# A change to a kernel

A Trainium2 kernel in raw Bass. Each change is traced through the code before it is run; then its result is given, and at the end why.

## The inputs

The reference program's inputs, by name, type and shape:

~~~text
L0_attn_hidden_states: float32 [2, 4096, 256]
L0_attn_W_in: float32 [256, 1288]
L0_attn_conv_w: float32 [768, 4]
L0_attn_conv_b: float32 [768]
L0_attn_dt_bias: float32 [8]
L0_attn_A_log: float32 [8]
L0_attn_D: float32 [8]
L0_attn_rms_w: float32 [512]
L0_attn_W_out: float32 [512, 256]
L0_attn_ln_g: float32 [256]
L0_attn_ln_b: float32 [256]
L0_ffn_weight: float32 [256, 256]
L0_ffn_aux_weight1: float32 [256, 256]
L0_ffn_aux_weight2: float32 [256, 256]
L0_ffn_bias: float32 [256]
~~~

## The kernel

This version passes the check below. Parts that the changes do not touch are left out, as marked.

~~~python
from contextlib import ExitStack
import numpy as np
import concourse.bass as bass
from concourse import mybir
F32 = mybir.dt.float32
F32R = mybir.dt.float32r
ALU = mybir.AluOpType
ACT = mybir.ActivationFunctionType
AXIS = mybir.AxisListType
P = 128
D = 256
DI = 512
H = 8
HD = DI // H
NS = 128
CONV = DI + 2 * NS
TAPS = 4
KD = D // P
KI = DI // P
CT = CONV // P
NG = CT // 2
Q = 2
HALO = TAPS - 1
PH = HALO + P
EPS = 1e-5
BIG = -1e30
BUF = 3
FB = D + H
ZC, CC, FC = 0, DI, DI + CONV
WC = FC + FB
GH = 4
GROUPS = Q * H // GH
LO = 32
HALF = P // 2
LOG_TERMS = 6
SOFT_STEPS = LOG_TERMS + 5
def log1p_coefficients():
    w = (1 - np.cos(np.pi * (np.arange(64) + 0.5) / 64)) / 18
    s = np.sqrt(w)
    fit = np.polynomial.Chebyshev.fit(w, 2 * np.arctanh(s) / s, LOG_TERMS - 1, domain=[0, 1 / 9])
    return [float(c) for c in fit.convert(kind=np.polynomial.Polynomial).coef]
def program(nc, x, w_in, conv_w, conv_b, dt_bias, a_log, d_skip, rms_w, w_out, ln_g, ln_b,
# ... lines 43 to 47 left out
    with ExitStack() as ctx:
        def sb(name, shape, dt=F32):
            return ctx.enter_context(nc.sbuf_tensor(name, shape, dt))
        def sem(name):
            return ctx.enter_context(nc.semaphore(name))
        def sems(name, n):
            return [sem(f"{name}{i}") for i in range(n)]
        ring0, ring1, e_bank0, e_bank1, xt_bank, bg_bank, yoff_bank, yd_bank = [
            ctx.enter_context(nc.psum_tensor(n, [P, 512], F32))
            for n in ("ring0", "ring1", "e_bank0", "e_bank1", "xt_bank", "bg_bank", "yoff_bank", "yd_bank")]
        e_bank = [e_bank0, e_bank1]
        nw = KD * (DI + CONV + H)
        lay1 = sb("lay1", [P, 2 * Q * H * P])
        lay2 = sb("lay2", [P, 4 * Q * DI])
        win = lay1[:, 0:nw].rearrange("p (k n) -> p k n", k=KD)
        wh = sb("wh", [P, KD, WC], F32R)
        wl = sb("wl", [P, KD, WC], F32R)
        nf = KD * D
        nsel = 2 * H * P
        f1s = lay1[:, nw:nw + nf].rearrange("p (k n) -> p k n", k=KD)
        f2s = lay1[:, nw + nf:nw + 2 * nf].rearrange("p (k n) -> p k n", k=KD)
        sel = lay2[:, 0:nsel].rearrange("p (j t) -> p j t", t=P)
        mask = lay2[:, nsel:nsel + 4 * P].rearrange("p (j t) -> p j t", t=P)
        f3s = lay2[:, nsel + 4 * P:nsel + 4 * P + nf].rearrange("p (k n) -> p k n", k=KD)
        f23 = lay2[:, nsel + 4 * P + nf:nsel + 4 * P + 2 * nf].rearrange("p (k n) -> p k n", k=KD)
        at_g = nsel + 4 * P + 2 * nf
        sel_g = lay2[:, at_g:at_g + GROUPS * P].rearrange("p (g t) -> p g t", t=P)
        brow = sb("brow", [P, FB])
        bias_r = sb("bias_r", [P, FB], F32R)
        ones_r = sb("ones_r", [P, P], F32R)
# ... lines 78 to 81 left out
        a_neg = sb("a_neg", [P, Q * H])
# ... lines 83 to 85 left out
        ident = sb("ident", [P, P])
        ones = sb("ones", [P, P])
        upto = sb("upto", [P, P])
        after = sb("after", [P, P])
        minus_r = sb("minus_r", [P, GROUPS, GH, P], F32R)
        sel_r = sb("sel_r", [P, GROUPS, P], F32R)
        own = sb("own", [P, GH])
        nhalf = sb("nhalf", [P, 2])
        xin = sb("xin", [P, BUF, Q, D])
# ... lines 95 to 98 left out
        dts = sb("dts", [P, BUF, Q * H])
# ... lines 100 to 117 left out
        a_wide = sb("a_wide", [P, P])
        w16 = sb("w16", [P, Q * H])
        rows = sb("rows", [P, P], F32R)
        spread = sb("spread", [P, GH, P], F32R)
        xsb = sb("xsb", [P, Q, DI])
        xdt = sb("xdt", [P, Q, DI])
        xw = sb("xw", [P, Q, DI])
        xd = sb("xd", [P, Q, DI])
        btg = sb("btg", [P, Q, 2 * P])
        mm = lay1[:, 0:Q * H * P].rearrange("p (q h t) -> p q h t", q=Q, h=H)
# ... lines 128 to 142 left out
        s_gp = sem("s_gp")
        s_const = sem("s_const")
        s_high = sem("s_high")
        s_sel = sem("s_sel")
# ... lines 147 to 163 left out
        a_done, res_chain, res_done = map(sem, ("a_done", "res_chain", "res_done"))
        sums_in_psum, sums_read, rows_done, spread_done, w16_done, total_done = map(
            sem, ("sums_in_psum", "sums_read", "rows_done", "spread_done", "w16_done", "total_done"))
        (xt2_in_psum, xsb_done, xdt_done, xw_done, xd_done, sdec_done, bg_in_psum, bg_read, yoff_in_psum, t1_done,
         t2_done, st_in_psum, state_done, yd_in_psum, y_done, yg_done, ss_done, sse_done, rr_done, yt_in_psum, yts_done,
         o_in_psum, h_done, st2_done, mv2_done, ve2_done, rs2_done, shift2_done, hn_done, hg_done, out_done) = (
            sems(n, Q) for n in (
                "xt2_in_psum", "xsb_done", "xdt_done", "xw_done", "xd_done", "sdec_done", "bg_in_psum", "bg_read",
                "yoff_in_psum", "t1_done", "t2_done", "st_in_psum", "state_done", "yd_in_psum", "y_done", "yg_done",
                "ss_done", "sse_done", "rr_done", "yt_in_psum", "yts_done", "o_in_psum", "h_done", "st2_done",
                "mv2_done", "ve2_done", "rs2_done", "shift2_done", "hn_done", "hg_done", "out_done"))
        e_in_psum, e_done, m_done = ([sems(f"{n}{q}_", 2) for q in range(Q)] for n in ("e_in_psum", "e_done", "m_done"))
        def begun(step):
            return not isinstance(step, int) or step >= 0
        def apart(eng):
            eng.sem_inc(s_apart, 1)
        def live(step):
            return not isinstance(step, int) or 0 <= step < steps
        def before(k, q):
            return (k, 0) if q else (k - 1, 1)
        first, last = BUF, (steps - 2) // BUF * BUF
        def passes(eng, one_pass):
            for k in range(-2, first):
                one_pass(k, k % BUF)
            with eng.Fori(first // BUF, last // BUF) as i:
                for b in range(BUF):
                    one_pass(i * BUF + b, b)
            for k in range(last, steps + 2):
                one_pass(k, k % BUF)
        def conv_bank(ct):
            return (ring0, ring0, ring1, ring1, ring0, ring1)[ct][:, 0:Q * PH].rearrange("p (q t) -> p q t", q=Q)
        def heads(ap):
            return ap.rearrange("p (h c) -> p h c", h=H)
        def per_head(ap):
            return ap.unsqueeze(2).to_broadcast([P, H, HD])
        def count16(k, b):
            if isinstance(k, int):
                return 16 * (k // BUF + 1)
            return (k - b) // BUF * 16 + 16
        block = ctx.enter_context(nc.Block())
        @block.sync
        def _(sp):
            for b in range(BUF):
                sp.sem_inc(stored[b], 16)
            def load(step, b, rows_at):
                sp.dma_start(xin[:, b], x_t[rows_at, :, :]).then_inc(x_loaded[b], 16)
            for j in range(BUF):
                load(j, j, slice(j * P, (j + 1) * P))
            loads = [
                (win[:, :, :], w_in.rearrange("(k p) n -> p k n", p=P)),
                (f1s[:, :, :], f1t.rearrange("(k p) n -> p k n", p=P)),
                (f2s[:, :, :], f2t.rearrange("(k p) n -> p k n", p=P)),
                (f3s[:, :, :], f3.rearrange("(k p) n -> p k n", p=P)),
                (wo[:, :, :], w_out.rearrange("(k p) n -> p k n", p=P)),
                (rmsw[:, :], rms_w), (cw[:, :, :], conv_w.rearrange("(k p) n -> p k n", p=P)), (cb[:, :], conv_b),
                (a_neg[:, 0:H], a_log.partition_broadcast(P)),
                (a_neg[:, H:2 * H], a_log.partition_broadcast(P)), (d_bc[:, :], d_skip.partition_broadcast(P)),
                (lng[:, :], ln_g.partition_broadcast(P)), (lnb[:, :], ln_b.partition_broadcast(P)),
            ]
            for dst, src in loads:
                sp.dma_start(dst, src).then_inc(s_load, 16)
            sp.wait_ge(s_gp, 1)
            for row in (0, LO):
                sp.dma_start(brow[row:row + 1, 0:D], f_bias.rearrange("(a n) -> a n", a=1)).then_inc(s_load, 16)
                sp.dma_start(brow[row:row + 1, D:FB], dt_bias.rearrange("(a n) -> a n", a=1)).then_inc(s_load, 16)
            def rows_of(step):
                return slice(step * P, (step + 1) * P) if isinstance(step, int) else bass.ds(step * P, P)
            def one_pass(k, b, loads_on=True):
                b1 = (b + 1) % BUF
                if live(k + 1) and loads_on and live(k + 1 + BUF):
                    sp.wait_ge(res_done, k + 2)
                    load(k + 1 + BUF, b1, rows_of(k + 1 + BUF))
                if live(k - 1):
                    sp.wait_ge(out_done[0], k)
                    sp.wait_ge(out_done[1], k)
                    bo = (b - 1) % BUF
                    sp.dma_start(out_t[rows_of(k - 1), :, :], obuf[:, bo]).then_inc(stored[bo], 16)
            stop = (steps - 1 - BUF) // BUF * BUF
            for k in range(-2, first):
                one_pass(k, k % BUF)
            with sp.Fori(first // BUF, stop // BUF) as i:
                for b in range(BUF):
                    one_pass(i * BUF + b, b)
            for k in range(stop, steps + 1):
                one_pass(k, k % BUF)
            for b in range(BUF):
                sp.wait_ge(stored[b], 16 + 16 * len(range(b, steps, BUF)))
        n_loads = 13 + 4
        @block.gpsimd
        def _(pool):
            g = nc.gpsimd
            g.memset(brow[:, :], 0.0).then_inc(s_gp, 1)
            g.memset(ident[:, :], 0.0).then_inc(s_gp, 1)
            g.memset(ones[:, :], 1.0).then_inc(s_gp, 1)
            g.memset(mask[:, :, :], 0.0).then_inc(s_gp, 1)
            g.memset(sel[:, :, :], 0.0).then_inc(s_gp, 1)
            g.memset(nhalf[:, :], -0.5).then_inc(s_gp, 1)
            g.memset(a_wide[:, :], 0.0).then_inc(s_gp, 1)
            g.memset(state[:, :, :], 0.0).then_inc(s_gp, 1)
            g.memset(xhl[:, 0, :, :, :, 0:HALO].bitcast(F32), 0.0).then_inc(halo_done, 1)
            pool.wait_ge(s_gp, 8)
            g.affine_select(out=ident[:, :], in_=ident[:, :], compare_op=ALU.not_equal, fill=1.0, base=0,
                            pattern=[[-1, P]], channel_multiplier=1).then_inc(s_gp, 1)
            g.affine_select(out=upto[:, :], in_=ones[:, :], compare_op=ALU.is_ge, fill=0.0, base=0,
                            pattern=[[1, P]], channel_multiplier=-1).then_inc(s_gp, 1)
            g.affine_select(out=after[:, :], in_=ones[:, :], compare_op=ALU.is_gt, fill=0.0, base=0,
                            pattern=[[-1, P]], channel_multiplier=1).then_inc(s_gp, 1)
            g.affine_select(out=mask[:, 0], in_=mask[:, 0], compare_op=ALU.is_ge, fill=BIG, base=0,
                            pattern=[[1, P]], channel_multiplier=-1).then_inc(s_gp, 1)
            g.affine_select(out=mask[:, 1], in_=mask[:, 1], compare_op=ALU.is_ge, fill=BIG, base=HALF,
                            pattern=[[1, P]], channel_multiplier=-1).then_inc(s_gp, 1)
            g.affine_select(out=mask[:, 2], in_=mask[:, 2], compare_op=ALU.not_equal, fill=1.0, base=-HALF,
                            pattern=[[-1, P]], channel_multiplier=1).then_inc(s_gp, 1)
            g.affine_select(out=sel[:, :, :], in_=sel[:, :, :], compare_op=ALU.not_equal, fill=1.0, base=0,
                            pattern=[[-1, Q * H], [0, P]], channel_multiplier=1).then_inc(s_gp, 1)
            pool.wait_ge(s_gp, 15)
            g.affine_select(out=sel[:, :, :], in_=sel[:, :, :], compare_op=ALU.not_equal, fill=1.0, base=-LO,
                            pattern=[[-1, Q * H], [0, P]], channel_multiplier=1).then_inc(s_const, 1)
            pool.wait_ge(s_load, 16 * n_loads)
            pool.wait_ge(s_split, 1)
            def layer_norm_scale(k):
                pool.wait_ge(mv1_done, k + 1)
                apart(pool)
                g.tensor_scalar(ve1[:, :], mv1[:, :, 1], EPS, 1.0, ALU.add, ALU.mult).then_inc(ve1_done, 1)
                pool.wait_ge(ve1_done, k + 1)
                g.tensor_tensor(rs1[:, :], ve1[:, :], nhalf[:, :], ALU.pow).then_inc(rs1_done, 1)
            def halo(k, b):
                if not isinstance(k, int) or k > 0:
                    pool.wait_ge(xl_done, k)
                    apart(pool)
                    last_columns = xhl[:, (b - 1) % BUF].rearrange("p a k q t -> p (a k q) t")[:, :, P:PH]
                    g.tensor_copy(xhl[:, b].rearrange("p a k q t -> p (a k q) t")[:, :, 0:HALO], last_columns)\
                        .then_inc(halo_done, 1)
            def residual(k, b):
                pool.wait_ge(f_read[0], k + 1)
                pool.wait_ge(f_read[1], k + 1)
                if begun(k - BUF):
                    pool.wait_ge(out_done[0], k - BUF + 1)
                    pool.wait_ge(out_done[1], k - BUF + 1)
                g.tensor_tensor(res[:, b], xin[:, b], ft[:, :, :], ALU.add).then_inc(res_chain, 1)
            def residual_bias(k, b):
                pool.wait_ge(res_chain, k + 1)
                g.tensor_tensor(res[:, b], res[:, b], lnb[:, :].unsqueeze(1).to_broadcast([P, Q, D]), ALU.add)\
                    .then_inc(res_done, 1)
            def state_weights(k, b):
                pool.wait_ge(sums_read, k + 1)
                if begun(k - 1):
                    pool.wait_ge(xw_done[0], k)
                    pool.wait_ge(xw_done[1], k)
                g.tensor_tensor(w16[:, :], dts[:, b], exs[:, b, Q * H:2 * Q * H], ALU.mult).then_inc(w16_done, 1)
                g.tensor_tensor(exs[:, b, 2 * Q * H:3 * Q * H], exs[:, b, 0:Q * H], exs[:, b, Q * H:2 * Q * H], ALU.mult)\
                    .then_inc(total_done, 1)
            def spread_rows(k):
                pool.wait_ge(rows_done, k + 1)
                if begun(k - 1):
                    pool.wait_ge(e_in_psum[1][0], k)
                    pool.wait_ge(e_in_psum[1][1], k)
                n = LO + Q * H
                shape = [n, GH, P]
                g.tensor_tensor(spread[0:n], rows[0:n, :].bitcast(F32).unsqueeze(1).to_broadcast(shape),
                                own[0:n, :].unsqueeze(2).to_broadcast(shape), ALU.mult).then_inc(spread_done, 1)
            def scale_x(k, q):
                pool.wait_ge(xsb_done[q], k + 1)
                pool.wait_ge(w16_done, k + 1)
                g.tensor_tensor(heads(xw[:, q]), heads(xsb[:, q]), per_head(w16[:, q * H:(q + 1) * H]), ALU.mult)\
                    .then_inc(xw_done[q], 1)
            def x_times_dt(k, b, q):
                pool.wait_ge(xsb_done[q], k + 1)
                if begun(k - 1):
                    pool.wait_ge(yd_in_psum[q], k)
                g.tensor_tensor(heads(xdt[:, q]), heads(xsb[:, q]), per_head(dts[:, b, q * H:(q + 1) * H]), ALU.mult)\
                    .then_inc(xdt_done[q], 1)
            def decay_state(k, b, q):
                if begun(k - 1):
                    pool.wait_ge(state_done[q], k)
                pool.wait_ge(total_done, k + 1)
                g.tensor_tensor(heads(sdec[:, q]), heads(state[:, q]),
                                per_head(exs[:, b, 2 * Q * H + q * H:2 * Q * H + (q + 1) * H]), ALU.mult)\
                    .then_inc(sdec_done[q], 1)
            def skip_x(k, q):
                pool.wait_ge(xsb_done[q], k + 1)
                if begun(k - 1):
                    pool.wait_ge(t2_done[q], k)
                g.tensor_tensor(heads(xd[:, q]), heads(xsb[:, q]), per_head(d_bc[:, :]), ALU.mult)\
                    .then_inc(xd_done[q], 1)
            def add_skip(k, q):
                pool.wait_ge(t1_done[q], k + 1)
                pool.wait_ge(xd_done[q], k + 1)
                g.tensor_tensor(t2[:, q], t1[:, q], xd[:, q], ALU.add).then_inc(t2_done[q], 1)
            def rms_scale(k, q):
                pool.wait_ge(ss_done[q], k + 1)
                apart(pool)
                g.tensor_scalar(sse[:, q:q + 1], ss[:, q:q + 1], 1.0 / DI, EPS, ALU.mult, ALU.add).then_inc(sse_done[q], 1)
                pool.wait_ge(sse_done[q], k + 1)
                g.tensor_tensor(rr[:, q:q + 1], sse[:, q:q + 1], nhalf[:, 0:1], ALU.pow).then_inc(rr_done[q], 1)
# ... lines 359 to 369 left out
            def output(k, b, q):
                pool.wait_ge(hn_done[q], k + 1)
                pool.wait_ge(stored[b], count16(k, b))
                g.tensor_tensor(obuf[:, b, q], hh[:, q], lng[:, :], ALU.mult).then_inc(hg_done[q], 1)
                pool.wait_ge(hg_done[q], k + 1)
                g.tensor_tensor(obuf[:, b, q], obuf[:, b, q], res[:, b, q], ALU.add).then_inc(out_done[q], 1)
            def one_pass(k, b):
# ... lines 377 to 397 left out
                    layer_norm_scale(k + 2)
                if live(k):
                    scale_x(k, 0)
                    x_times_dt(k, b, 0)
                if live(k - 1):
                    rms_scale(k - 1, 1)
                if live(k):
# ... lines 405 to 409 left out
                if live(k):
                    skip_x(k, 1)
                    add_skip(k, 1)
                    x_times_dt(k, b, 1)
            passes(pool, one_pass)
        @block.vector
        def _(dve):
            v = nc.vector
            dve.wait_ge(s_load, 16 * n_loads)
            dve.wait_ge(s_an, 1)
            v.tensor_scalar(a_neg[:, :], a_neg[:, :], -1.0, None, ALU.mult).then_inc(s_split, 1)
            parts = [(win[:, :, 0:DI], ZC, DI, 1.0), (win[:, :, DI:DI + CONV], CC, CONV, 1.0),
                     (win[:, :, DI + CONV:DI + CONV + H], FC + D, H, 1.0)]
            for src, at, n, scale in (parts[0], parts[2]):
                v.tensor_scalar(wh[:, :, at:at + n], src, scale, None, ALU.mult).then_inc(s_high, 1)
            v.tensor_copy(bias_r[:, :], brow[:, :]).then_inc(s_high, 1)
            dve.wait_ge(s_const, 1)
            low, high = slice(0, HALF), slice(HALF, P)
            v.tensor_scalar(minus_r[low, :, :, :], sel[low, :, :].rearrange("p (g j) t -> p g j t", j=GH), -1.0, None, ALU.mult)
            v.tensor_copy(minus_r[high, :, :, :].rearrange("p g j t -> p (g j) t"),
                          mask[high, 1].unsqueeze(1).to_broadcast([HALF, Q * H, P]))
            v.tensor_copy(rows[low, :], a_wide[low, :])
            v.tensor_copy(rows[high, :], mask[high, 2])
            v.tensor_reduce(sel_g[:, :, :], sel[:, :, :].rearrange("p (g j) t -> p g t j", j=GH), AXIS.X, ALU.add)
            v.tensor_reduce(own[:, :], sel[:, :, 0].rearrange("p (g j) -> p j g", j=GH), AXIS.X, ALU.add).then_inc(s_sel, 1)
            v.tensor_copy(ones_r[:, :], ones[:, :])
            v.tensor_copy(spread[low, :, :], a_wide[low, :].unsqueeze(1).to_broadcast([HALF, GH, P]))
            v.tensor_copy(spread[high, :, :], mask[high, 0].unsqueeze(1).to_broadcast([HALF, GH, P]))
            dve.wait_ge(s_high, 4)
            dve.wait_ge(s_sel, 1)
            v.tensor_copy(sel_r[low, :, :], sel_g[low, :, :])
            v.tensor_copy(sel_r[high, :, :], ident[high, :].unsqueeze(1).to_broadcast([HALF, GROUPS, P]))
            for src, at, n, scale in parts:
                for kd in range(KD):
                    v.scalar_tensor_tensor(out=wl[:, kd, at:at + n], in0=src[:, kd], scalar=scale,
# ... lines 445 to 453 left out
            def norm_stats(k, b):
                dve.wait_ge(x_loaded[b], count16(k, b))
                if begun(k - 1):
                    dve.wait_ge(mv1_done, k)
                for q in range(Q):
                    last = v.bn_stats(st1[:, q], xin[:, b, q])
                last.then_inc(st1_done, 1)
            def norm_mean_var(k):
                dve.wait_ge(st1_done, k + 1)
                if begun(k - 1):
                    dve.wait_ge(xn_done, k)
                apart(dve)
                for q in range(Q):
                    last = v.bn_aggr(mv1[:, q], st1[:, q])
                last.then_inc(mv1_done, 1)
            def norm_apply(k, b):
                if begun(k - BUF):
                    dve.wait_ge(h_done[1], k - BUF + 1)
                dve.wait_ge(rs1_done, k + 1)
                for q in range(Q):
                    last = v.tensor_scalar(xn[:, b, q], xin[:, b, q], mv1[:, q, 0:1], rs1[:, q:q + 1],
                                           ALU.subtract, ALU.mult)
                last.then_inc(xn_done, 1)
            def low_part(k, b):
                dve.wait_ge(xh_done, k + 1)
                high, low = (xhl[:, b, a, :, :, HALO:PH].rearrange("p k q t -> p (k q) t") for a in (0, 1))
                v.tensor_tensor(low, ring1[:, :].rearrange("p (j t) -> p j t", t=P), high.bitcast(F32), ALU.subtract)\
                    .then_inc(xl_done, 1)
            def tap(k, ct, t):
                if t == 0:
                    dve.wait_ge(u_done[ct], k + 1)
                else:
                    dve.wait_ge(tap_done[ct], HALO * k + t)
                v.scalar_tensor_tensor(out=u[:, ct], in0=conv_bank(ct)[:, :, t:t + P], scalar=cw[:, ct, t:t + 1],
                                       in1=u[:, ct], op0=ALU.mult, op1=ALU.add).then_inc(tap_done[ct], 1)
            def softplus(k, b, i):
# ... lines 490 to 514 left out
                                                 in1=relu[:, :, :].rearrange("p q h -> p (q h)"),
                                                 op0=ALU.mult, op1=ALU.add)
                else:
                    twice = [P, 2, Q * H]
                    wide = a_wide[:, 0:2 * LO].rearrange("p (r n) -> p r n", r=2)[:, :, 0:Q * H]
                    v.tensor_tensor(wide, dts[:, b].unsqueeze(1).to_broadcast(twice),
                                    a_neg[:, :].unsqueeze(1).to_broadcast(twice), ALU.mult).then_inc(a_done, 1)
                    return
                ins.then_inc(soft, 1)
            def low_rows(k):
                dve.wait_ge(sums_read, k + 1)
                v.tensor_tensor(rows[LO:LO + Q * H, :], bg_bank[LO:LO + Q * H, 64:64 + P],
                                rows[LO:LO + Q * H, :].bitcast(F32), ALU.subtract).then_inc(rows_done, 1)
            def weigh(k, q, half):
                dve.wait_ge(e_done[q][half], k + 1)
                dve.wait_ge(bg_read[q], k + 1)
                if begun(k - 1):
                    dve.wait_ge(yd_in_psum[q], k)
                hs = slice(4 * half, 4 * half + 4)
                v.tensor_tensor(mm[:, q, hs], e_bank[half][:, :].rearrange("p (j t) -> p j t", t=P),
                                btg[:, q, P:2 * P].unsqueeze(1).to_broadcast([P, 4, P]), ALU.mult).then_inc(m_done[q][half], 1)
            def scale_off(k, b, q):
                dve.wait_ge(yoff_in_psum[q], k + 1)
                v.tensor_tensor(heads(t1[:, q]), heads(yoff_bank[:, :]), per_head(exs[:, b, q * H:(q + 1) * H]), ALU.mult)\
                    .then_inc(t1_done[q], 1)
            def new_state(k, q):
                dve.wait_ge(st_in_psum[q], k + 1)
                dve.wait_ge(sdec_done[q], k + 1)
                v.tensor_tensor(state[:, q], xt_bank[:, :], sdec[:, q], ALU.add).then_inc(state_done[q], 1)
            def add_diag(k, q):
                dve.wait_ge(yd_in_psum[q], k + 1)
                dve.wait_ge(t2_done[q], k + 1)
                v.tensor_tensor(yd_bank[:, :], yd_bank[:, :], t2[:, q], ALU.add).then_inc(y_done[q], 1)
            def apply_gate(k, b, q):
                dve.wait_ge(y_done[q], k + 1)
                v.tensor_tensor(yg[:, q], yd_bank[:, :], gate[:, b, q], ALU.mult).then_inc(yg_done[q], 1)
            def last_h(k, b, q):
                if begun(k - 1):
                    dve.wait_ge(hg_done[q], k)
                dve.wait_ge(o_in_psum[q], k + 1)
                dve.wait_ge(rr_done[q], k + 1)
                v.scalar_tensor_tensor(out=hh[:, q], in0=yoff_bank[:, 0:D], scalar=rr[:, q:q + 1], in1=xn[:, b, q],
                                       op0=ALU.mult, op1=ALU.add).then_inc(h_done[q], 1)
            def last_stats(k, q):
                dve.wait_ge(h_done[q], k + 1)
                if begun(k - 1):
                    dve.wait_ge(mv2_done[q], k)
                v.bn_stats(st2[:, q], hh[:, q]).then_inc(st2_done[q], 1)
            def last_mean_var(k, q):
                dve.wait_ge(st2_done[q], k + 1)
                if begun(k - 1):
                    dve.wait_ge(shift2_done[q], k)
                apart(dve)
                v.bn_aggr(mv2[:, q], st2[:, q]).then_inc(mv2_done[q], 1)
# ... lines 569 to 649 left out
        def _(act):
# ... lines 651 to 661 left out
            def high_part(k, b):
                act.wait_ge(xt_in_psum, k + 1)
                s.activation(xhl[:, b, 0, :, :, HALO:PH].rearrange("p k q t -> p (k q) t"),
                             ring1[:, :].rearrange("p (j t) -> p j t", t=P), ACT.Copy).then_inc(xh_done, 1)
# ... lines 666 to 674 left out
            def conv_in(k, ct):
                act.wait_ge(c_in_psum[ct], k + 1)
                if begun(k - 1):
                    act.wait_ge(xs_done[ct // 2], k)
                s.activation(u[:, ct], conv_bank(ct)[:, :, HALO:PH], ACT.Identity, bias=cb[:, ct:ct + 1],
                             scale=cw[:, ct, HALO:TAPS]).then_inc(u_done[ct], 1)
            def softplus_exp(k):
                act.wait_ge(f_read[0], k + 1)
                act.wait_ge(f_read[1], k + 1)
                s.activation(ee[:, :], vabs[:, :, :].rearrange("p q h -> p (q h)"), ACT.Exp, scale=-1.0)\
                    .then_inc(ee_done, 1)
            def conv_silu(k, b, c):
                act.wait_ge(tap_done[2 * c], HALO * (k + 1))
                act.wait_ge(tap_done[2 * c + 1], HALO * (k + 1))
                part = slice(2 * c, 2 * c + 2)
                s.activation(xs[:, b, part], u[:, part], ACT.Silu).then_inc(xs_done[c], 1)
            def z_silu(k, b, q):
                act.wait_ge(z_in_psum[q], k + 1)
                bank = (ring1, ring0)[q]
                s.activation(gate[:, b, q], bank[:, :], ACT.Silu).then_inc(gate_done[q], 1)
            def sums(k, b):
                act.wait_ge(sums_in_psum, k + 1)
                if begun(k - 1):
                    act.wait_ge(e_in_psum[1][0], k)
                    act.wait_ge(e_in_psum[1][1], k)
                    act.wait_ge(spread_done, k)
                s.activation(exs[:, b, 0:2 * Q * H], bg_bank[:, 0:2 * Q * H], ACT.Exp)
                s.activation(rows[0:LO + Q * H, :], bg_bank[0:LO + Q * H, 64:64 + P], ACT.Copy).then_inc(sums_read, 1)
            def x_tokens(k, q):
                act.wait_ge(xt2_in_psum[q], k + 1)
                s.activation(xsb[:, q], xt_bank[:, :], ACT.Copy).then_inc(xsb_done[q], 1)
            def b_and_g(k, q):
                if begun(k - 1):
                    act.wait_ge(st_in_psum[q], k)
                    act.wait_ge(m_done[q][0], k)
                    act.wait_ge(m_done[q][1], k)
                act.wait_ge(bg_in_psum[q], k + 1)
                s.activation(btg[:, q], bg_bank[:, 0:2 * P], ACT.Copy).then_inc(bg_read[q], 1)
            def decay(k, q, half):
                act.wait_ge(e_in_psum[q][half], k + 1)
                s.activation(e_bank[half][:, :], e_bank[half][:, :], ACT.Exp).then_inc(e_done[q][half], 1)
            def last_apply(k, q):
                act.wait_ge(h_done[q], k + 1)
                act.wait_ge(st2_done[q], k + 1)
                act.wait_ge(shift2_done[q], k + 1)
                s.activation(hh[:, q], hh[:, q], ACT.Identity, bias=shift2[:, q:q + 1], scale=rs2[:, q:q + 1])\
                    .then_inc(hn_done[q], 1)
            def square(k, q):
                act.wait_ge(yg_done[q], k + 1)
                s.activation(junk[:, q], yg[:, q], ACT.Square, accum_out=ss[:, q:q + 1]).then_inc(ss_done[q], 1)
            def y_channels(k, q):
                act.wait_ge(yt_in_psum[q], k + 1)
                s.activation(yts[:, q].rearrange("p k t -> p (k t)"), yd_bank[:, :], ACT.Copy).then_inc(yts_done[q], 1)
            def one_pass(k, b):
                b1, b2 = (b + 1) % BUF, (b + 2) % BUF
# ... lines 730 to 739 left out
                if live(k):
                    decay(k, 0, 0)
                    x_tokens(k, 0)
                    b_and_g(k, 0)
                if live(k + 1):
                    conv_in(k + 1, 1)
                if live(k):
# ... lines 747 to 755 left out
                    conv_in(k + 1, 5)
                if live(k):
                    x_tokens(k, 1)
                if live(k + 1):
                    conv_silu(k + 1, b1, 0)
                if live(k):
                    b_and_g(k, 1)
# ... lines 763 to 783 left out
        def _(pe):
# ... lines 785 to 796 left out
            def transpose_x(k, b):
                pe.wait_ge(xn_done, k + 1)
                if begun(k - 1):
                    pe.wait_ge(tap_done[5], HALO * k)
                for kd in range(KD):
                    for q in range(Q):
                        at = (kd * Q + q) * P
                        last = tr(ring1[:, at:at + P], xn[:, b, q, kd * P:(kd + 1) * P], ident[:, :])
                last.then_inc(xt_in_psum, 1)
            def split_products(out, pairs, first=True):
                n = len(pairs)
                for i, (a, c) in enumerate(pairs):
                    last = mul(out, a, c, start=first and i == 0, stop=i == n - 1)
                return last
# ... lines 811 to 863 left out
            def x_tokens(k, b, q):
                pe.wait_ge(xs_done[0], k + 1)
                pe.wait_ge(xs_done[1], k + 1)
                if begun(k - 1):
                    pe.wait_ge(state_done[q], k)
                elif q == 1:
                    pe.wait_ge(xsb_done[0], k + 1)
                for ct in range(KI):
                    last = tr(xt_bank[:, ct * P:(ct + 1) * P], xs[:, b, ct, q], ident[:, :])
                last.then_inc(xt2_in_psum[q], 1)
            def b_and_g(k, b, q):
                if q == 0:
                    pe.wait_ge(rows_done, k + 1)
                else:
                    pe.wait_ge(bg_read[0], k + 1)
                pe.wait_ge(xs_done[2], k + 1)
                tr(bg_bank[:, 0:P], xs[:, b, KI, q], ident[:, :])
                mul(bg_bank[:, P:2 * P], xs[:, b, KI, q], xs[:, b, KI + 1, q], start=True, stop=True)\
                    .then_inc(bg_in_psum[q], 1)
            def exponents(k, q, half):
                pe.wait_ge(spread_done, k + 1)
                if begun(k - 1 + q):
                    pe.wait_ge(m_done[1 - q][half], k + q)
                bank = e_bank[half]
                mul(bank[:, :], rows[:, :], minus_r[:, 2 * q + half].rearrange("p j t -> p (j t)"), start=True, stop=False)
                mul(bank[:, :], sel_r[:, 2 * q + half], spread[:, :, :].rearrange("p j t -> p (j t)"), start=False, stop=True)\
                    .then_inc(e_in_psum[q][half], 1)
            def y_off(k, b, q):
                kp, qp = before(*before(k, q))
                if begun(kp):
                    pe.wait_ge(h_done[qp], kp + 1)
                elif q == 1:
                    pe.wait_ge(t1_done[0], k + 1)
                if begun(k - 1):
                    pe.wait_ge(state_done[q], k)
                pe.wait_ge(xs_done[2], k + 1)
                mul(yoff_bank[:, :], xs[:, b, KI + 1, q], state[:, q], start=True, stop=True).then_inc(yoff_in_psum[q], 1)
# ... lines 901 to 919 left out
            def transpose_y(k, q):
                pe.wait_ge(yg_done[q], k + 1)
                for ki in range(KI):
                    last = tr(yd_bank[:, ki * P:(ki + 1) * P], yg[:, q, ki * P:(ki + 1) * P], ident[:, :])
                last.then_inc(yt_in_psum[q], 1)
# ... lines 925 to 988 left out
def kernel(**inputs):
# ... lines 990 to 1013 left out
    for name, value in laid_out.items():
        value = _np.ascontiguousarray(value)
        arrays[f"in_{name}_dram"] = value
        args.append(nc.dram_tensor(f"in_{name}_dram", value.shape, _mybir.dt.from_np(value.dtype), kind="ExternalInput").ap())
    args.append(nc.dram_tensor("out_0_dram", laid_out["x"].shape, _mybir.dt.float32, kind="ExternalOutput").ap())
# ... lines 1019 to 1022 left out
~~~

## The check

Each version is built for the chip and then run in the instruction-level simulator with its race detector on. The run must end, and the outputs must be finite and agree with the reference within bounds. A version can fail by a data race, a semaphore race, a deadlock, NaN or inf, wrong values, a read of memory that it has not written, or a refusal by the build. The simulator fills memory that was never written with NaN and refuses most reads of bytes that still belong to an earlier tile. The race detector takes semaphore waits and drains, with what follows from them, as order. Queue order serves between TensorE's matmuls and transposes, except in the row-tile case below; on another engine it does not order a compute instruction's write after an earlier compute instruction's read, whatever the distance. It also counts as data races, when nothing orders them, two engines on one PSUM bank and 32-partition quadrant, reads included; two matmuls from different row tiles of one tiling mode into one bank and quadrant; and two Pool instructions in which different Q7 cores both read or both write the same 16 partitions, the cores being counted from each operand's start partition. A wait on an engine's compute instruction covers its earlier compute instructions. Most reads of SBUF or PSUM bytes last written under another tensor's name are refused, padding included.

## Change 1, to the kernel above

~~~diff
--- before.py
+++ after.py
@@ -23,7 +23,7 @@
 HALO = TAPS - 1
 PH = HALO + P
 EPS = 1e-5
-BIG = -1e30
+BIG = -2.0 ** 100
 BUF = 3
 FB = D + H
 ZC, CC, FC = 0, DI, DI + CONV
@@ -31,7 +31,8 @@
 GH = 4
 GROUPS = Q * H // GH
 LO = 32
-HALF = P // 2
+QUAD = 4
+END = 3 * LO + Q * H
 LOG_TERMS = 6
 SOFT_STEPS = LOG_TERMS + 5
 def log1p_coefficients():
@@ -63,15 +64,13 @@
         wh = sb("wh", [P, KD, WC], F32R)
         wl = sb("wl", [P, KD, WC], F32R)
         nf = KD * D
-        nsel = 2 * H * P
         f1s = lay1[:, nw:nw + nf].rearrange("p (k n) -> p k n", k=KD)
         f2s = lay1[:, nw + nf:nw + 2 * nf].rearrange("p (k n) -> p k n", k=KD)
-        sel = lay2[:, 0:nsel].rearrange("p (j t) -> p j t", t=P)
-        mask = lay2[:, nsel:nsel + 4 * P].rearrange("p (j t) -> p j t", t=P)
-        f3s = lay2[:, nsel + 4 * P:nsel + 4 * P + nf].rearrange("p (k n) -> p k n", k=KD)
-        f23 = lay2[:, nsel + 4 * P + nf:nsel + 4 * P + 2 * nf].rearrange("p (k n) -> p k n", k=KD)
-        at_g = nsel + 4 * P + 2 * nf
-        sel_g = lay2[:, at_g:at_g + GROUPS * P].rearrange("p (g t) -> p g t", t=P)
+        mask = lay2[:, 0:QUAD * P].rearrange("p (j t) -> p j t", t=P)
+        pair = lay2[:, QUAD * P:2 * QUAD * P].rearrange("p (j t) -> p j t", t=P)
+        sel = lay2[:, 2 * QUAD * P:2 * QUAD * P + Q * H]
+        f3s = lay2[:, 2 * QUAD * P + Q * H:2 * QUAD * P + Q * H + nf].rearrange("p (k n) -> p k n", k=KD)
+        f23 = lay2[:, 2 * QUAD * P + Q * H + nf:2 * QUAD * P + Q * H + 2 * nf].rearrange("p (k n) -> p k n", k=KD)
         brow = sb("brow", [P, FB])
         bias_r = sb("bias_r", [P, FB], F32R)
         ones_r = sb("ones_r", [P, P], F32R)
@@ -87,8 +86,11 @@
         ones = sb("ones", [P, P])
         upto = sb("upto", [P, P])
         after = sb("after", [P, P])
-        minus_r = sb("minus_r", [P, GROUPS, GH, P], F32R)
-        sel_r = sb("sel_r", [P, GROUPS, P], F32R)
+        left = sb("left", [P, GROUPS, P], F32R)
+        right = sb("right", [P, GH, P], F32R)
+        member = sb("member", [P, GROUPS])
+        owner = sb("owner", [P, GH])
+        inner = sb("inner", [P, GH])
         own = sb("own", [P, GH])
         nhalf = sb("nhalf", [P, 2])
         xin = sb("xin", [P, BUF, Q, D])
@@ -118,7 +120,6 @@
         a_wide = sb("a_wide", [P, P])
         w16 = sb("w16", [P, Q * H])
         rows = sb("rows", [P, P], F32R)
-        spread = sb("spread", [P, GH, P], F32R)
         xsb = sb("xsb", [P, Q, DI])
         xdt = sb("xdt", [P, Q, DI])
         xw = sb("xw", [P, Q, DI])
@@ -165,11 +166,11 @@
         sums_in_psum, sums_read, rows_done, spread_done, w16_done, total_done = map(
             sem, ("sums_in_psum", "sums_read", "rows_done", "spread_done", "w16_done", "total_done"))
         (xt2_in_psum, xsb_done, xdt_done, xw_done, xd_done, sdec_done, bg_in_psum, bg_read, yoff_in_psum, t1_done,
-         t2_done, st_in_psum, state_done, yd_in_psum, y_done, yg_done, ss_done, sse_done, rr_done, yt_in_psum, yts_done,
+         t2_done, st_in_psum, state_done, g_done, yd_in_psum, y_done, yg_done, ss_done, sse_done, rr_done, yt_in_psum, yts_done,
          o_in_psum, h_done, st2_done, mv2_done, ve2_done, rs2_done, shift2_done, hn_done, hg_done, out_done) = (
             sems(n, Q) for n in (
                 "xt2_in_psum", "xsb_done", "xdt_done", "xw_done", "xd_done", "sdec_done", "bg_in_psum", "bg_read",
-                "yoff_in_psum", "t1_done", "t2_done", "st_in_psum", "state_done", "yd_in_psum", "y_done", "yg_done",
+                "yoff_in_psum", "t1_done", "t2_done", "st_in_psum", "state_done", "g_done", "yd_in_psum", "y_done", "yg_done",
                 "ss_done", "sse_done", "rr_done", "yt_in_psum", "yts_done", "o_in_psum", "h_done", "st2_done",
                 "mv2_done", "ve2_done", "rs2_done", "shift2_done", "hn_done", "hg_done", "out_done"))
         e_in_psum, e_done, m_done = ([sems(f"{n}{q}_", 2) for q in range(Q)] for n in ("e_in_psum", "e_done", "m_done"))
@@ -256,7 +257,7 @@
             g.memset(ident[:, :], 0.0).then_inc(s_gp, 1)
             g.memset(ones[:, :], 1.0).then_inc(s_gp, 1)
             g.memset(mask[:, :, :], 0.0).then_inc(s_gp, 1)
-            g.memset(sel[:, :, :], 0.0).then_inc(s_gp, 1)
+            g.memset(sel[:, :], 0.0).then_inc(s_gp, 1)
             g.memset(nhalf[:, :], -0.5).then_inc(s_gp, 1)
             g.memset(a_wide[:, :], 0.0).then_inc(s_gp, 1)
             g.memset(state[:, :, :], 0.0).then_inc(s_gp, 1)
@@ -268,17 +269,42 @@
                             pattern=[[1, P]], channel_multiplier=-1).then_inc(s_gp, 1)
             g.affine_select(out=after[:, :], in_=ones[:, :], compare_op=ALU.is_gt, fill=0.0, base=0,
                             pattern=[[-1, P]], channel_multiplier=1).then_inc(s_gp, 1)
-            g.affine_select(out=mask[:, 0], in_=mask[:, 0], compare_op=ALU.is_ge, fill=BIG, base=0,
-                            pattern=[[1, P]], channel_multiplier=-1).then_inc(s_gp, 1)
-            g.affine_select(out=mask[:, 1], in_=mask[:, 1], compare_op=ALU.is_ge, fill=BIG, base=HALF,
-                            pattern=[[1, P]], channel_multiplier=-1).then_inc(s_gp, 1)
-            g.affine_select(out=mask[:, 2], in_=mask[:, 2], compare_op=ALU.not_equal, fill=1.0, base=-HALF,
-                            pattern=[[-1, P]], channel_multiplier=1).then_inc(s_gp, 1)
-            g.affine_select(out=sel[:, :, :], in_=sel[:, :, :], compare_op=ALU.not_equal, fill=1.0, base=0,
-                            pattern=[[-1, Q * H], [0, P]], channel_multiplier=1).then_inc(s_gp, 1)
-            pool.wait_ge(s_gp, 15)
-            g.affine_select(out=sel[:, :, :], in_=sel[:, :, :], compare_op=ALU.not_equal, fill=1.0, base=-LO,
-                            pattern=[[-1, Q * H], [0, P]], channel_multiplier=1).then_inc(s_const, 1)
+            g.memset(pair[:, :, :], 0.0).then_inc(s_gp, 1)
+            pool.wait_ge(s_gp, 12)
+            g.affine_select(out=a_wide[:, H * Q:LO], in_=a_wide[:, H * Q:LO], compare_op=ALU.not_equal, fill=-BIG, base=-2,
+                            pattern=[[-2, LO - H * Q]], channel_multiplier=1).then_inc(s_gp, 1)
+            g.affine_select(out=a_wide[:, 2 * LO + H * Q:3 * LO], in_=a_wide[:, 2 * LO + H * Q:3 * LO], compare_op=ALU.not_equal,
+                            fill=1.0, base=-66, pattern=[[-2, LO - H * Q]], channel_multiplier=1).then_inc(s_gp, 1)
+            for r in range(QUAD):
+                g.affine_select(out=mask[:, r], in_=mask[:, r], compare_op=ALU.is_ge, fill=BIG, base=30 + LO * r,
+                                pattern=[[1, P]], channel_multiplier=-2).then_inc(s_gp, 1)
+            for r in range(QUAD):
+                g.affine_select(out=pair[:, r], in_=pair[:, r], compare_op=ALU.not_equal, fill=1.0, base=30 + LO * r,
+                                pattern=[[1, P]], channel_multiplier=-2).then_inc(s_gp, 1)
+            g.affine_select(out=sel[:, :], in_=sel[:, :], compare_op=ALU.not_equal, fill=1.0, base=0,
+                            pattern=[[-1, Q * H]], channel_multiplier=1).then_inc(s_gp, 1)
+            g.affine_select(out=own[:, :], in_=ones[:, 0:GH], compare_op=ALU.is_ge, fill=0.0, base=-Q * H,
+                            pattern=[[0, GH]], channel_multiplier=1).then_inc(s_gp, 1)
+            g.affine_select(out=inner[:, :], in_=ones[:, 0:GH], compare_op=ALU.is_ge, fill=0.0, base=-2 * LO - Q * H,
+                            pattern=[[0, GH]], channel_multiplier=1).then_inc(s_gp, 1)
+            pool.wait_ge(s_gp, 25)
+            g.affine_select(out=a_wide[:, H * Q:LO], in_=a_wide[:, H * Q:LO], compare_op=ALU.not_equal, fill=BIG, base=0,
+                            pattern=[[0, LO - H * Q]], channel_multiplier=1).then_inc(s_gp, 1)
+            g.affine_select(out=a_wide[:, 2 * LO + H * Q:3 * LO], in_=a_wide[:, 2 * LO + H * Q:3 * LO], compare_op=ALU.not_equal,
+                            fill=-1.0, base=-68, pattern=[[-2, LO - H * Q]], channel_multiplier=1).then_inc(s_gp, 1)
+            for r in range(QUAD):
+                g.affine_select(out=pair[:, r], in_=pair[:, r], compare_op=ALU.not_equal, fill=1.0, base=29 + LO * r,
+                                pattern=[[1, P]], channel_multiplier=-2).then_inc(s_gp, 1)
+            g.affine_select(out=own[:, :], in_=own[:, :], compare_op=ALU.is_ge, fill=0.0, base=LO - 1,
+                            pattern=[[0, GH]], channel_multiplier=-1).then_inc(s_gp, 1)
+            g.affine_select(out=inner[:, :], in_=inner[:, :], compare_op=ALU.is_ge, fill=0.0, base=3 * LO - 1,
+                            pattern=[[0, GH]], channel_multiplier=-1).then_inc(s_gp, 1)
+            for r in range(1, QUAD):
+                pool.wait_ge(s_gp, 33 if r == 1 else 32 + r)
+                g.affine_select(out=sel[:, :], in_=sel[:, :], compare_op=ALU.not_equal, fill=1.0, base=-LO * r,
+                                pattern=[[-1, Q * H]], channel_multiplier=1).then_inc(s_gp, 1)
+            pool.wait_ge(s_gp, 36)
+            pool.sem_inc(s_const, 1)
             pool.wait_ge(s_load, 16 * n_loads)
             pool.wait_ge(s_split, 1)
             def layer_norm_scale(k):
@@ -320,19 +346,22 @@
                     pool.wait_ge(e_in_psum[1][1], k)
                 n = LO + Q * H
                 shape = [n, GH, P]
-                g.tensor_tensor(spread[0:n], rows[0:n, :].bitcast(F32).unsqueeze(1).to_broadcast(shape),
+                g.tensor_tensor(right[0:n], rows[0:n, :].bitcast(F32).unsqueeze(1).to_broadcast(shape),
                                 own[0:n, :].unsqueeze(2).to_broadcast(shape), ALU.mult).then_inc(spread_done, 1)
+                part = slice(2 * LO, END)
+                pool.wait_ge(spread_done, 2 * k + 1)
+                g.tensor_tensor(left[part], rows[part, :].bitcast(F32).unsqueeze(1).to_broadcast(shape),
+                                inner[part, :].unsqueeze(2).to_broadcast(shape), ALU.mult).then_inc(spread_done, 1)
+                pool.wait_ge(spread_done, 2 * (k + 1))
+                apart(pool)
+            def mask_g(k, q):
+                pool.wait_ge(bg_read[q], k + 1)
+                g.tensor_tensor(btg[:, q, P:2 * P], btg[:, q, P:2 * P], upto[:, :], ALU.mult).then_inc(g_done[q], 1)
             def scale_x(k, q):
                 pool.wait_ge(xsb_done[q], k + 1)
                 pool.wait_ge(w16_done, k + 1)
                 g.tensor_tensor(heads(xw[:, q]), heads(xsb[:, q]), per_head(w16[:, q * H:(q + 1) * H]), ALU.mult)\
                     .then_inc(xw_done[q], 1)
-            def x_times_dt(k, b, q):
-                pool.wait_ge(xsb_done[q], k + 1)
-                if begun(k - 1):
-                    pool.wait_ge(yd_in_psum[q], k)
-                g.tensor_tensor(heads(xdt[:, q]), heads(xsb[:, q]), per_head(dts[:, b, q * H:(q + 1) * H]), ALU.mult)\
-                    .then_inc(xdt_done[q], 1)
             def decay_state(k, b, q):
                 if begun(k - 1):
                     pool.wait_ge(state_done[q], k)
@@ -398,7 +427,7 @@
                     layer_norm_scale(k + 2)
                 if live(k):
                     scale_x(k, 0)
-                    x_times_dt(k, b, 0)
+                    mask_g(k, 0)
                 if live(k - 1):
                     rms_scale(k - 1, 1)
                 if live(k):
@@ -410,7 +439,7 @@
                 if live(k):
                     skip_x(k, 1)
                     add_skip(k, 1)
-                    x_times_dt(k, b, 1)
+                    mask_g(k, 1)
             passes(pool, one_pass)
         @block.vector
         def _(dve):
@@ -424,21 +453,23 @@
                 v.tensor_scalar(wh[:, :, at:at + n], src, scale, None, ALU.mult).then_inc(s_high, 1)
             v.tensor_copy(bias_r[:, :], brow[:, :]).then_inc(s_high, 1)
             dve.wait_ge(s_const, 1)
-            low, high = slice(0, HALF), slice(HALF, P)
-            v.tensor_scalar(minus_r[low, :, :, :], sel[low, :, :].rearrange("p (g j) t -> p g j t", j=GH), -1.0, None, ALU.mult)
-            v.tensor_copy(minus_r[high, :, :, :].rearrange("p g j t -> p (g j) t"),
-                          mask[high, 1].unsqueeze(1).to_broadcast([HALF, Q * H, P]))
-            v.tensor_copy(rows[low, :], a_wide[low, :])
-            v.tensor_copy(rows[high, :], mask[high, 2])
-            v.tensor_reduce(sel_g[:, :, :], sel[:, :, :].rearrange("p (g j) t -> p g t j", j=GH), AXIS.X, ALU.add)
-            v.tensor_reduce(own[:, :], sel[:, :, 0].rearrange("p (g j) -> p j g", j=GH), AXIS.X, ALU.add).then_inc(s_sel, 1)
+            for table, of, kind in ((member, "p (g j) -> p g j", ALU.add), (owner, "p (g j) -> p j g", ALU.add)):
+                v.tensor_reduce(table[:, :], sel[:, :].rearrange(of, j=GH), AXIS.X, kind).then_inc(s_sel, 1)
             v.tensor_copy(ones_r[:, :], ones[:, :])
-            v.tensor_copy(spread[low, :, :], a_wide[low, :].unsqueeze(1).to_broadcast([HALF, GH, P]))
-            v.tensor_copy(spread[high, :, :], mask[high, 0].unsqueeze(1).to_broadcast([HALF, GH, P]))
+            dve.wait_ge(s_sel, 2)
+            for r in range(QUAD):
+                rows_of, data = slice(r * LO, (r + 1) * LO), slice(r * LO, r * LO + Q * H)
+                v.tensor_copy(right[rows_of], mask[rows_of, r].unsqueeze(1).to_broadcast([LO, GH, P]))
+                v.tensor_copy(left[rows_of], pair[rows_of, r].unsqueeze(1).to_broadcast([LO, GROUPS, P])).then_inc(s_sel, 1)
+                dve.wait_ge(s_sel, 3 + 2 * r)
+                if r < 2:
+                    v.tensor_copy(left[data], member[data, :].unsqueeze(2).to_broadcast([Q * H, GROUPS, P])).then_inc(s_sel, 1)
+                else:
+                    v.tensor_scalar(right[data], owner[data, :].unsqueeze(2).to_broadcast([Q * H, GH, P]), -1.0, None, ALU.mult)\
+                        .then_inc(s_sel, 1)
+            v.tensor_tensor(own[:, :], own[:, :], owner[:, :], ALU.add)
+            v.tensor_tensor(inner[:, :], inner[:, :], member[:, :], ALU.add)
             dve.wait_ge(s_high, 4)
-            dve.wait_ge(s_sel, 1)
-            v.tensor_copy(sel_r[low, :, :], sel_g[low, :, :])
-            v.tensor_copy(sel_r[high, :, :], ident[high, :].unsqueeze(1).to_broadcast([HALF, GROUPS, P]))
             for src, at, n, scale in parts:
                 for kd in range(KD):
                     v.scalar_tensor_tensor(out=wl[:, kd, at:at + n], in0=src[:, kd], scalar=scale,
@@ -515,24 +546,27 @@
                                                  in1=relu[:, :, :].rearrange("p q h -> p (q h)"),
                                                  op0=ALU.mult, op1=ALU.add)
                 else:
-                    twice = [P, 2, Q * H]
-                    wide = a_wide[:, 0:2 * LO].rearrange("p (r n) -> p r n", r=2)[:, :, 0:Q * H]
-                    v.tensor_tensor(wide, dts[:, b].unsqueeze(1).to_broadcast(twice),
-                                    a_neg[:, :].unsqueeze(1).to_broadcast(twice), ALU.mult).then_inc(a_done, 1)
+                    shape = [P, QUAD, Q * H]
+                    wide = a_wide[:, :].rearrange("p (r n) -> p r n", r=QUAD)[:, :, 0:Q * H]
+                    v.tensor_tensor(wide, dts[:, b].unsqueeze(1).to_broadcast(shape),
+                                    a_neg[:, :].unsqueeze(1).to_broadcast(shape), ALU.mult).then_inc(a_done, 1)
                     return
                 ins.then_inc(soft, 1)
             def low_rows(k):
                 dve.wait_ge(sums_read, k + 1)
-                v.tensor_tensor(rows[LO:LO + Q * H, :], bg_bank[LO:LO + Q * H, 64:64 + P],
-                                rows[LO:LO + Q * H, :].bitcast(F32), ALU.subtract).then_inc(rows_done, 1)
+                for at in (LO, 2 * LO):
+                    low = slice(at, at + Q * H)
+                    last = v.tensor_tensor(rows[low, :], bg_bank[low, 64:64 + P], rows[low, :].bitcast(F32), ALU.subtract)
+                last.then_inc(rows_done, 1)
             def weigh(k, q, half):
                 dve.wait_ge(e_done[q][half], k + 1)
-                dve.wait_ge(bg_read[q], k + 1)
+                dve.wait_ge(g_done[q], k + 1)
                 if begun(k - 1):
                     dve.wait_ge(yd_in_psum[q], k)
                 hs = slice(4 * half, 4 * half + 4)
-                v.tensor_tensor(mm[:, q, hs], e_bank[half][:, :].rearrange("p (j t) -> p j t", t=P),
-                                btg[:, q, P:2 * P].unsqueeze(1).to_broadcast([P, 4, P]), ALU.mult).then_inc(m_done[q][half], 1)
+                v.scalar_tensor_tensor(out=mm[:, q, hs], in0=e_bank[half][:, :].rearrange("p (j t) -> p j t", t=P), scalar=1.0,
+                                       in1=btg[:, q, P:2 * P].unsqueeze(1).to_broadcast([P, 4, P]),
+                                       op0=ALU.min, op1=ALU.mult).then_inc(m_done[q][half], 1)
             def scale_off(k, b, q):
                 dve.wait_ge(yoff_in_psum[q], k + 1)
                 v.tensor_tensor(heads(t1[:, q]), heads(yoff_bank[:, :]), per_head(exs[:, b, q * H:(q + 1) * H]), ALU.mult)\
@@ -697,9 +731,9 @@
                 if begun(k - 1):
                     act.wait_ge(e_in_psum[1][0], k)
                     act.wait_ge(e_in_psum[1][1], k)
-                    act.wait_ge(spread_done, k)
+                    act.wait_ge(spread_done, 2 * k)
                 s.activation(exs[:, b, 0:2 * Q * H], bg_bank[:, 0:2 * Q * H], ACT.Exp)
-                s.activation(rows[0:LO + Q * H, :], bg_bank[0:LO + Q * H, 64:64 + P], ACT.Copy).then_inc(sums_read, 1)
+                s.activation(rows[0:END, :], bg_bank[0:END, 64:64 + P], ACT.Copy).then_inc(sums_read, 1)
             def x_tokens(k, q):
                 act.wait_ge(xt2_in_psum[q], k + 1)
                 s.activation(xsb[:, q], xt_bank[:, :], ACT.Copy).then_inc(xsb_done[q], 1)
@@ -719,6 +753,15 @@
                 act.wait_ge(shift2_done[q], k + 1)
                 s.activation(hh[:, q], hh[:, q], ACT.Identity, bias=shift2[:, q:q + 1], scale=rs2[:, q:q + 1])\
                     .then_inc(hn_done[q], 1)
+            def x_times_dt(k, b, q):
+                act.wait_ge(xsb_done[q], k + 1)
+                act.wait_ge(a_done, k + 1)
+                if begun(k - 1):
+                    act.wait_ge(yd_in_psum[q], k)
+                for h in range(H):
+                    head = slice(h * HD, (h + 1) * HD)
+                    last = s.activation(xdt[:, q, head], xsb[:, q, head], ACT.Copy, scale=dts[:, b, q * H + h:q * H + h + 1])
+                last.then_inc(xdt_done[q], 1)
             def square(k, q):
                 act.wait_ge(yg_done[q], k + 1)
                 s.activation(junk[:, q], yg[:, q], ACT.Square, accum_out=ss[:, q:q + 1]).then_inc(ss_done[q], 1)
@@ -740,6 +783,7 @@
                 if live(k):
                     decay(k, 0, 0)
                     x_tokens(k, 0)
+                    x_times_dt(k, b, 0)
                     b_and_g(k, 0)
                 if live(k + 1):
                     conv_in(k + 1, 1)
@@ -756,6 +800,7 @@
                     conv_in(k + 1, 5)
                 if live(k):
                     x_tokens(k, 1)
+                    x_times_dt(k, b, 1)
                 if live(k + 1):
                     conv_silu(k + 1, b1, 0)
                 if live(k):
@@ -881,12 +926,11 @@
                 mul(bg_bank[:, P:2 * P], xs[:, b, KI, q], xs[:, b, KI + 1, q], start=True, stop=True)\
                     .then_inc(bg_in_psum[q], 1)
             def exponents(k, q, half):
-                pe.wait_ge(spread_done, k + 1)
+                pe.wait_ge(spread_done, 2 * (k + 1))
                 if begun(k - 1 + q):
                     pe.wait_ge(m_done[1 - q][half], k + q)
                 bank = e_bank[half]
-                mul(bank[:, :], rows[:, :], minus_r[:, 2 * q + half].rearrange("p j t -> p (j t)"), start=True, stop=False)
-                mul(bank[:, :], sel_r[:, 2 * q + half], spread[:, :, :].rearrange("p j t -> p (j t)"), start=False, stop=True)\
+                mul(bank[:, :], left[:, 2 * q + half], right[:, :, :].rearrange("p j t -> p (j t)"), start=True, stop=True)\
                     .then_inc(e_in_psum[q][half], 1)
             def y_off(k, b, q):
                 kp, qp = before(*before(k, q))
~~~

### Trace

1. Hunks in order.
- `BIG` becomes -2^100; `QUAD = 4`, `END = 112`.
- `lay2` is recut: `mask` 0:512, `pair` 512:1024, `sel` 1024:1040, then `f3s`, `f23`.
- `left`, `right`, `member`, `owner`, `inner` replace `minus_r`, `sel_r`, `spread`; `g_done` is new.
- Pool setup: new selects, `s_gp` waits 12, 25, 33 to 36, `s_const` by `sem_inc`.
- `spread_rows` writes `right[0:48]` and `left[64:112]`, two increments; `mask_g` replaces Pool's `x_times_dt`.
- DVE setup fills the tables, counted on `s_sel`.
- `a_wide` gets four data copies; `low_rows` covers rows 32:48 and 64:80; `weigh` waits `g_done` and clips at 1.
- ACT copies `rows[0:112]` and takes over `x_times_dt`.
- `exponents` becomes one matmul waiting `2 * (k + 1)`.

2. Do the `s_gp` counts match? Eight memsets give 8, three selects 11, the `pair` memset 12. Then 2+4+4+1+1+1 = 13 gives 25. Then 2+4+2 = 8 gives 33. The `sel` loop waits 33, 34, 35 and ends at 36. Every rewrite of `a_wide`, `pair`, `own`, `inner` and `sel` follows a wait covering the earlier write. `pool.sem_inc(s_const, 1)` is a sequencer instruction, but it stands behind `wait_ge(s_gp, 36)`, which is the completion count.

3. `s_sel`: the reduces give 2; trip r reaches 3+2r at the `left` copy (3, 5, 7, 9), which is what is waited for, and that wait covers the earlier `right` copy too. The data overwrite then adds one. The adds into `own` and `inner` carry no increment; Pool reads them after `rows_done`, raised by a later DVE instruction. All 128 rows of `left` and `right` are written under their names before the first matmul. Outputs and inputs of each copy start at the same partition 32r. `f3s` starts at 1040, clear of Pool's bytes.

4. Values of the static rows, p = 32r+16+i. `pair` is 1 where 30+32r+s-2p = 0, so s = 32r+2+2i, and with base 29 at s+1. `mask` stays 0 for t >= 32r+2+2i and is `BIG` below. The pairs run over s = 2..33, 34..65, 66..97, 98..129; s = 0 and 1 need no pair mask. Each s from 2 on therefore has one mask row.

5. Rows rebuilt every step. PE's `sums` is left out; by the old use of `rows`, row p of `bg_bank[:, 64:192]` is the running sum of column p of `a_wide`.
- Column 16+i holds `BIG` at token 0 and `-BIG` at 2i+2: the sum is `BIG` for t < 2i+2 and exactly 0 after, a power of two cancelling. `own` is 1 on rows 16:32, so `right` equals `mask[:, 0]` there.
- Column 80+i holds 1 at 66+2i and -1 at 68+2i: the sum is 1 at 66+2i and 67+2i, which is `pair[:, 2]`. `inner` is 1 on rows 80:96.
- DVE's `wide` writes only columns 32r:32r+16, leaving these constants intact.
- Rows 0:16 (high) and 32:48 (low): `member` times `rows * owner` gives +cum[t]. Rows 64:80 (low) and 96:112 (high): `rows * member` times `-owner` gives -cum[s].

The exponent is cum[t] - cum[s] plus the mask, as before.

6. Can inf appear? The only unmasked entries above the diagonal are s = t+1 within a pair, with exponent dt·exp(a_log) of one token; this is finite unless a single token's decay nears 88. `min` with 1.0 clips it and `upto` (1 where t >= s) zeroes it through `mask_g`. Products 0 × 2^100 are 0, and masked entries go to exp of -2^100, which is 0. No NaN source is found.

7. ACT now reads `bg_bank[0:112, 64:192]`, against 0:48 before. The writer is in `sums`, which is left out and unchanged, so how many partitions it writes is not printed; `a_wide` is declared and zeroed as `[P, P]`. `rows[112:128]` is no longer initialised, and no printed line reads it.

8. `spread_done`: step 0 raises 1, waits 1, raises 2, waits 2; step 5 waits 11 and 12. PE waits 2(k+1); ACT `sums(k)` waits 2k before rewriting `rows`, covering both Pool reads and, through `rows_done`, DVE's. The writes of `right` and `left` follow `e_in_psum[1][*] >= k`, and the Trainium skill (TensorE: Matmul & The Clock Gate) states that matmuls complete in program order, so the q = 0 reads are finished too.

9. The Q7 rule. The `left[part]` instruction starts at partition 64, so core 0 is counted on partitions 64:80, where full-width instructions use core 4. Is a neighbour unordered with it? `wait_ge(spread_done, 2 * k + 1)` covers every earlier Pool instruction, and `wait_ge(spread_done, 2 * (k + 1))` holds back every later one. `shape` is [48, 4, 128]; 112-64 = 48 and `GROUPS` = `GH` = 4.

10. `low_rows` reads `bg_bank` quadrants 1 and 2 after `sums_read`; PE's `b_and_g(k, 0)` waits `rows_done`, raised by the last of the two. One PSUM input each.

11. `btg`: ACT writes, `bg_read` releases `mask_g`, `g_done` releases `weigh`, `m_done[q][*] >= k` releases ACT's next write. `mask_g` touches only columns P:2P, all in SBUF. The chain is complete.

12. ACT `x_times_dt` reads `xsb` after `xsb_done`, and ACT's `x_tokens(k+1, q)` overwrites it; queue order does not count here. That write waits `xt2_in_psum[q] >= k+2`, and PE's `x_tokens` waits `xs_done[0] >= k+2`, raised by `conv_silu(k + 1, b1, 0)`, printed after both `x_times_dt` calls in the pass. That orders it. `xdt` waits `yd_in_psum[q] >= k`; `dts` waits `a_done`, raised by an instruction that follows the `dts` write on DVE. The guard on the rewrite of `dts[:, b]` three steps on lies in the omitted part of `softplus`. On the operand: the Trainium skill (ScalarE: Activation LUTs) allows scale as a per-partition pointer; on a restriction particular to `Copy` the Trainium skill does not say.

13. Waits lost with Pool's `x_times_dt`: `xsb_done`, repeated in `scale_x` and `skip_x`, and `yd_in_psum`, which guarded `xdt` and moved with it.

14. Deadlock? `weigh(k, 1, *)` now depends on `mask_g(k, 1)`, queued behind `add_skip(k, 1)`, which needs `t1_done[1]` from DVE's `scale_off(k, b, 1)`. A cycle exists if DVE issues `weigh(k, 1)` first. Likewise `rms_scale(k - 1, 1)` sits behind `mask_g(k, 0)`, which needs PE's `b_and_g(k, 0)`. The DVE and PE `one_pass` bodies are left out; the printed lines show no cycle.

15. Space: `minus_r` (8 KiB), `sel_r` and `spread` go, and two 2 KiB tensors come, so use shrinks.

16. Weighing. No printed line yields a fault: counts agree, the rebuilt rows reproduce the static tables, and each new access has an ordering wait. The riskiest new access is Pool's write of `left[64:112]` from an offset start partition, closed by the waits on `spread_done` at `2 * k + 1` and `2 * (k + 1)`. What remains open sits in omitted code: the DVE order of step 14 first, then the extent of `sums`, then a builder objection to the pointer scale on `Copy`. The version is expected to pass.

Verdict before the run: it passes the check (chance of passing: 66 in 100).

### Result

The version passed the check.

## Why change 1 passed

A near version failed with a data race:

~~~text
RaceCondition: Serialization hazard (Pool instruction with Q7 core 4 reading SBUF partitions 64-79 then Pool instruction with Q7 core 0 reading SBUF partitions 64-79): the earlier instruction is Pool instruction #49 and engine Pool is only synchronized with Pool instructions through #48 when the current instruction issues; two Q7 cores both reading, or both writing, the same 16 SBUF partitions at the same time can corrupt data and hang the Pool engine (seen on trn2 hardware). Make the Pool engine wait for the earlier instruction's completion before it issues the current one.
Earlier instruction:
[cut]
~~~

From that version to this one:

~~~diff
--- before.py
+++ after.py
@@ -350,6 +350,9 @@
                                 own[0:n, :].unsqueeze(2).to_broadcast(shape), ALU.mult).then_inc(spread_done, 1)
                 part = slice(2 * LO, END)
+                pool.wait_ge(spread_done, 2 * k + 1)
                 g.tensor_tensor(left[part], rows[part, :].bitcast(F32).unsqueeze(1).to_broadcast(shape),
                                 inner[part, :].unsqueeze(2).to_broadcast(shape), ALU.mult).then_inc(spread_done, 1)
+                pool.wait_ge(spread_done, 2 * (k + 1))
+                apart(pool)
             def mask_g(k, q):
                 pool.wait_ge(bg_read[q], k + 1)
~~~

The weakest place is the second product in `spread_rows`, whose operands `left[part]`, `rows[part, :]` and `inner[part, :]` start at partition 64. The deciding rule comes from the check and the message: Q7 cores are counted from the operand's start partition, and two cores may not both read, or both write, the same 16 partitions unordered. Here core 0 serves partitions 64-79, which core 4 serves in any full-width Pool instruction. In the earlier kernel the product into `spread[0:n]` started at partition 0, so its cores agreed with its neighbours'.

The near version lacked `pool.wait_ge(spread_done, 2 * k + 1)`, along with the later wait and `apart(pool)`. Its message names core 4 reading 64-79 in instruction #49, then core 0 reading them, with Pool synchronized only through #48. The `right[0:n]` product spans 48 partitions, cores 0 to 2, so #49 is likely a full-width instruction queued before `spread_rows`; the pair is cut from the message. Waiting on the `right` product covers all earlier Pool instructions, #49 included.

`pool.wait_ge(spread_done, 2 * (k + 1))` closes the reverse case, a later full-width instruction meeting core 0; a version lacking only that wait is not run. The hazard is real on trn2; the simulator pass settles nothing about the chip.

The trace in hindsight. Step 9 decided it: core 0 against core 4 on partitions 64:80, and the two `spread_done` waits, match the near version's message. Recounted, `s_gp` runs 8, 11, 12, 25, 33, 36 and `s_sel` 3, 5, 7, 9.

Steps 5 and 7 rested on PE's left-out `sums`; step 11 left aside the unprinted PE code that raises `st_in_psum`, which ACT's `b_and_g` also waits on before rewriting `btg`; step 12 rested on left-out `softplus` lines for the `dts` write; step 14 on unprinted `one_pass` bodies. For this run the result settles the open doubts: no cycle through `mask_g`, `bg_bank[0:END, 64:64 + P]` is written before it is read, and the build accepts a pointer `scale` on `ACT.Copy`.

To carry over. When a change adds a Pool compute instruction whose operands start at a partition other than 0, recount the Q7 cores from that start. Then check for a completion wait or an explicit drain both before and after it against Pool neighbours that also read, or also write, the same 16 partitions with another core.
